# A change to a kernel

A Trainium2 kernel in Tile for eight cores. Each change is traced through the code before it is run; then its result is given, and at the end why.

## The inputs

From the reference program:

~~~python
kernel_name = 'mk_adaln_d1_jaxref_r4_e501ff'
_drawn_inputs = setup_float32
def setup_float32(seed: int=0):
    np.random.seed(seed)
    _w = jnp.asarray
    def _L0_attn_setup():
        import jax, jax.numpy as jnp
        import numpy as np
        N_HEAD = 16
        key = jax.random.key(0)
        k1, k2, k3 = jax.random.split(key, 3)
        B, T, C = (4, 512, 512)
        x = jax.random.normal(k1, (B, T, C), dtype=jnp.float32)
        W_attn = jax.random.normal(k2, (3 * C, C), dtype=jnp.float32) * 0.02
        W_proj = jax.random.normal(k3, (C, C), dtype=jnp.float32) * 0.02
        return {'x': x, 'W_attn': W_attn, 'W_proj': W_proj}
    _L0_attn_in = _L0_attn_setup()
    def _L0_ffn_setup():
        import jax, jax.numpy as jnp
        import numpy as np
        B, P = (32, 64)
        DIMS = [512, 1024, 1024, 512]
        key = jax.random.key(0)
        ks = jax.random.split(key, 7)
        def lin(k, fan_out, fan_in):
            s = 1.0 / np.sqrt(fan_in)
            return jax.random.uniform(k, (fan_out, fan_in), jnp.float32, -s, s)
        return {'classifier_input': jax.random.normal(ks[0], (B, P, DIMS[0]), jnp.float32), 'W1': lin(ks[1], DIMS[1], DIMS[0]), 'b1': jax.random.uniform(ks[2], (DIMS[1],), jnp.float32, -0.02, 0.02), 'W2': lin(ks[3], DIMS[2], DIMS[1]), 'b2': jax.random.uniform(ks[4], (DIMS[2],), jnp.float32, -0.02, 0.02), 'W3': lin(ks[5], DIMS[3], DIMS[2]), 'b3': jax.random.uniform(ks[6], (DIMS[3],), jnp.float32, -0.02, 0.02)}
    _L0_ffn_in = _L0_ffn_setup()
    _L0_c = _w((lambda *s: np.random.randn(*s).astype(np.float32) * 0.05)(8, 512))
    _L0_wmod = _w((lambda *s: np.random.randn(*s).astype(np.float32) * 0.05)(512, 6 * 512) * 512 ** (-0.5))
    _d = {'L0_attn_x': _L0_attn_in['x'], 'L0_attn_W_attn': _L0_attn_in['W_attn'], 'L0_attn_W_proj': _L0_attn_in['W_proj'], 'L0_ffn_W1': _L0_ffn_in['W1'], 'L0_ffn_b1': _L0_ffn_in['b1'], 'L0_ffn_W2': _L0_ffn_in['W2'], 'L0_ffn_b2': _L0_ffn_in['b2'], 'L0_ffn_W3': _L0_ffn_in['W3'], 'L0_ffn_b3': _L0_ffn_in['b3'], 'L0_c': _L0_c, 'L0_wmod': _L0_wmod}
    _x0 = _d['L0_attn_x']
    _d['L0_attn_x'] = jax.random.normal(jax.random.fold_in(jax.random.key(0), 1), (8, 512, 512), dtype=_x0.dtype)
    del _x0
    return _d
def setup_float32(seed=0):
    import zlib
    import numpy as np
    out = dict(_drawn_inputs(seed))
    spreads = {}
    factors = {'L0_attn_W_attn': 8.0,
     'L0_attn_W_proj': 8.0,
     'L0_ffn_W1': 10.56,
     'L0_ffn_b1': 64.0,
     'L0_ffn_b2': 64.0,
     'L0_ffn_b3': 63.723,
     'L0_ffn_W2': 2.973}
    for name, (base, spread) in spreads.items():
        noise = np.random.default_rng([zlib.crc32(name.encode()), seed]).standard_normal(out[name].shape)
        drawn = base * np.exp(spread * noise) if base else spread * noise
        out[name] = jnp.asarray(drawn.astype(out[name].dtype))
    for name, factor in factors.items():
        out[name] = (out[name] * factor).astype(out[name].dtype)
    return out
def setup_inputs():
    return {k: jnp.asarray(v).astype(jnp.bfloat16) for k, v in setup_float32(0).items()}
~~~

## The kernel

This version passes the check below.

~~~python
import concourse.bass as bass
import concourse.tile as tile
from concourse import mybir
from concourse.libnrt import PhysicalAddress, TRN2_NUM_CORES_PER_NODE
from concourse.replica_groups import (
    get_dma_mask_from_physical,
    logical_to_physical_core_id,
)
F32 = mybir.dt.float32
BF16 = mybir.dt.bfloat16
ALU = mybir.AluOpType
ACT = mybir.ActivationFunctionType
AX = mybir.AxisListType
ENG = mybir.EngineType
P = 128
BATCH = ("core_a", "core_b", "hbm")
NG = {0: 4, 1: 2, 2: 1, 3: 1}
SCALE = float(32.0 ** -0.5)
GAP = object()
def input_shard_spec():
    return {
        "L0_attn_x": (BATCH, None, None),
        "L0_c": (BATCH, None),
    }
def rank0_route(arm):
    node, rank = arm.pa.node_id, arm.logical % 8
    mine = arm.logical % TRN2_NUM_CORES_PER_NODE
    phys0 = logical_to_physical_core_id(mine - rank, node)
    me = logical_to_physical_core_id(mine, node)
    target = PhysicalAddress.from_phys(phys0, node_id=node)
    mask = get_dma_mask_from_physical(me, phys0)
    return rank, target.pnc, target.rid, mask
def kernel(tc, ins, outs):
    nc = tc.nc
    x = ins["L0_attn_x"][0]
    c = ins["L0_c"]
    wat, wpr = ins["L0_attn_W_attn"], ins["L0_attn_W_proj"]
    w1, w2, w3 = ins["L0_ffn_W1"], ins["L0_ffn_W2"], ins["L0_ffn_W3"]
    b1, b2, b3 = ins["L0_ffn_b1"], ins["L0_ffn_b2"], ins["L0_ffn_b3"]
    wmod = ins["L0_wmod"]
    out = outs[0]
    V, S, G, T = nc.vector, nc.scalar, nc.gpsimd, nc.tensor
    from contextlib import ExitStack
    with ExitStack() as ctx:
        cp = ctx.enter_context(tc.sbuf_pool(name="const", bufs=1))
        wk = ctx.enter_context(tc.sbuf_pool(name="work", bufs=2))
        ps = ctx.enter_context(tc.psum_pool(name="ps", bufs=5))
        pg = ctx.enter_context(tc.psum_pool(name="pg", bufs=3))
        S.preload_act_table_set("natural_log_exp_and_others")
        c_sb = cp.tile([4, P], BF16, name="c_sb")
        nc.sync.dma_start(out=c_sb[:], in_=c[0, :].rearrange("(k p) -> k p", p=P))
        x_sb = cp.tile([P, 4, 512], BF16, name="x_sb")
        for i in range(4):
            nc.sync.dma_start(out=x_sb[:, i, :], in_=x[i * P:(i + 1) * P, :])
        wm = cp.tile([P, 4, 3072], BF16, name="wm")
        wmr = wmod.rearrange("(k p) j -> p k j", p=P)
        nc.sync.dma_start(out=wm[:, :, 0:1024], in_=wmr[:, :, 0:1024])
        waT = cp.tile([P, 4, 1536], BF16, name="waT")
        wpT = cp.tile([P, 4, 512], BF16, name="wpT")
        w1T = cp.tile([P, 4, 1024], BF16, name="w1T")
        w2T = cp.tile([P, 8, 1024], BF16, name="w2T")
        w3T = cp.tile([P, 8, 512], BF16, name="w3T")
        for f in range(3):
            nc.sync.dma_start_transpose(
                out=waT[:, :, f * 512:(f + 1) * 512], in_=wat[f * 512:(f + 1) * 512, :])
        b_sb = cp.tile([20, P], BF16, name="b_sb")
        nc.sync.dma_start(out=b_sb[0:8, :], in_=b1.rearrange("(k p) -> k p", p=P))
        nc.sync.dma_start(out=b_sb[8:16, :], in_=b2.rearrange("(k p) -> k p", p=P))
        nc.sync.dma_start(out=b_sb[16:20, :], in_=b3.rearrange("(k p) -> k p", p=P))
        nc.sync.dma_start(out=wm[:, :, 1024:3072], in_=wmr[:, :, 1024:3072])
        nc.sync.dma_start_transpose(out=wpT[:], in_=wpr[:, :])
        for f in range(2):
            nc.sync.dma_start_transpose(
                out=w1T[:, :, f * 512:(f + 1) * 512], in_=w1[f * 512:(f + 1) * 512, :])
        for f in range(4):
            nc.sync.dma_start_transpose(
                out=w2T[:, :, f * 256:(f + 1) * 256], in_=w2[f * 256:(f + 1) * 256, :])
        for f in range(2):
            nc.sync.dma_start_transpose(
                out=w3T[:, :, f * 256:(f + 1) * 256], in_=w3[f * 256:(f + 1) * 256, :])
        ident = cp.tile([P, P], BF16, name="ident")
        G.memset(ident[:], 0.0)
        G.affine_select(out=ident[:], in_=ident[:], compare_op=ALU.not_equal, fill=1.0,
                        base=0, pattern=[[-1, P]], channel_multiplier=1)
        mhalf = cp.tile([P, 4], F32, name="mhalf")
        G.memset(mhalf[:], -0.5)
        ones = cp.tile([P, P], BF16, name="ones")
        V.memset(ones[:], 1.0)
        M = []
        for i in range(4):
            m = cp.tile([P, P], BF16, name=f"M{i}")
            V.memset(m[:], 0.0)
            M.append(m)
        cc2 = wk.tile([4, 2, P], F32, name="cc2")
        V.tensor_scalar(out=cc2[:, 0, :], in0=c_sb[:], scalar1=0.0, scalar2=None, op0=ALU.min)
        V.tensor_scalar(out=cc2[:, 1, :], in0=c_sb[:], scalar1=0.0, scalar2=-2.0, op0=ALU.max, op1=ALU.mult)
        V.tensor_tensor(out=cc2[:, 1, :], in0=cc2[:, 1, :], in1=c_sb[:], op=ALU.add)
        ce = wk.tile([4, 2, P], F32, name="ce")
        S.activation(ce[:], cc2[:], ACT.Exp)
        th = wk.tile([4, P], F32, name="th")
        V.tensor_scalar(out=th[:], in0=ce[:, 1, :], scalar1=1.0, scalar2=None, op0=ALU.add)
        V.reciprocal(out=th[:], in_=th[:])
        V.tensor_tensor(out=th[:], in0=th[:], in1=ce[:, 0, :], op=ALU.mult)
        V.tensor_tensor(out=th[:], in0=th[:], in1=c_sb[:], op=ALU.mult)
        scp = pg.tile([P, 3, 4], BF16, name="scp", tag="g")
        for q in range(3):
            part = wk.tile([4, P], BF16, name="part", bufs=3)
            V.tensor_copy(out=part[:], in_=th[:])
            T.transpose(scp[:, q, :], part[:], ident[0:4, 0:4])
            if q < 2:
                V.tensor_tensor(out=th[:], in0=th[:], in1=part[:], op=ALU.subtract)
        sc = cp.tile([P, 3, 4], BF16, name="sc")
        V.tensor_copy(out=sc[:], in_=scp[:])
        md = cp.tile([P, 24], F32, name="md")
        def mod_cols(j0, j1):
            mp = pg.tile([P, j1 - j0, 3], F32, name="mp", tag="g")
            for j in range(j0, j1):
                for k in range(4):
                    T.matmul(mp[:, j - j0, :], lhsT=wm[:, k, j * P:(j + 1) * P],
                             rhs=sc[:, :, k], start=(k == 0), stop=(k == 3))
            V.tensor_reduce(out=md[:, j0:j1], in_=mp[:], axis=AX.X, op=ALU.add)
        def layernorm(src, dst, w):
            n = len(src)
            st = wk.tile([P, n, 6], F32, name="st" + w)
            mv = wk.tile([P, n, 2], F32, name="mv" + w)
            for k in range(n):
                V.bn_stats(out=st[:, k, :], in_=src[k])
                V.bn_aggr(out=mv[:, k, :], in_=st[:, k, :])
            ve = wk.tile([P, n], F32, name="ve" + w)
            V.tensor_scalar(out=ve[:], in0=mv[:, :, 1], scalar1=1e-5, scalar2=None, op0=ALU.add)
            rs = wk.tile([P, n], F32, name="rs" + w)
            G.tensor_tensor(out=rs[:], in0=ve[:], in1=mhalf[:, 0:n], op=ALU.pow)
            for k in range(n):
                V.tensor_scalar(out=dst[k], in0=src[k], scalar1=mv[:, k, 0:1], scalar2=rs[:, k:k + 1],
                                op0=ALU.subtract, op1=ALU.mult)
        xn = cp.tile([P, 4, 512], BF16, name="xn")
        for i in (0, 2):
            layernorm([x_sb[:, i, :], x_sb[:, i + 1, :]], [xn[:, i, :], xn[:, i + 1, :]], "1")
        mod_cols(0, 8)
        V.tensor_scalar(out=md[:, 4:8], in0=md[:, 4:8], scalar1=1.0, scalar2=None, op0=ALU.add)
        h1T = cp.tile([P, 4, 512], BF16, name="h1T")
        for ct in range(4):
            tp = ps.tile([P, 512], BF16, name="tp", tag="s")
            for i in range(4):
                T.transpose(tp[:, i * P:(i + 1) * P], xn[:, i, ct * P:(ct + 1) * P], ident[:])
            if ct % 2:
                S.activation(h1T[:, ct, :], tp[:], ACT.Identity, bias=md[:, ct:ct + 1], scale=md[:, 4 + ct:5 + ct])
            else:
                V.tensor_scalar(out=h1T[:, ct, :], in0=tp[:], scalar1=md[:, 4 + ct:5 + ct],
                                scalar2=md[:, ct:ct + 1], op0=ALU.mult, op1=ALU.add)
        maskn = cp.tile([P, P], F32, name="maskn")
        G.memset(maskn[:], 0.0)
        G.affine_select(out=maskn[:], in_=maskn[:], compare_op=ALU.is_ge, fill=-1e30,
                        base=0, pattern=[[-1, P]], channel_multiplier=1)
        maskT = cp.tile([P, P], BF16, name="maskT")
        G.memset(maskT[:], 0.0)
        G.affine_select(out=maskT[:], in_=maskT[:], compare_op=ALU.is_ge, fill=-1e30,
                        base=0, pattern=[[1, P]], channel_multiplier=-1)
        sel4 = cp.tile([P, 4], BF16, name="sel4")
        G.memset(sel4[:], 0.0)
        for r in range(4):
            G.affine_select(out=sel4[:], in_=sel4[:], compare_op=ALU.not_equal, fill=-1.0,
                            base=-32 * r, pattern=[[-1, 4]], channel_multiplier=1)
        sel = cp.tile([P, 4, P], BF16, name="sel")
        G.tensor_copy(out=sel[:], in_=sel4[:, :, None].to_broadcast([P, 4, P]))
        QT = cp.tile([P, 4, 512], BF16, name="QT")
        KT = cp.tile([P, 4, 512], BF16, name="KT")
        vsb = cp.tile([P, 4, 512], BF16, name="vsb")
        def qk(g):
            for ft, dst in ((g, QT), (4 + g, KT)):
                qp = pg.tile([P, 512], F32, name="qp", tag="g")
                for ct in range(4):
                    T.matmul(qp[:], lhsT=waT[:, ct, ft * P:(ft + 1) * P], rhs=h1T[:, ct, :],
                             start=(ct == 0), stop=(ct == 3))
                    if ct < 3:
                        yield 0.27
                evac(dst[:, g, :], qp[:])
                yield 0.27
        def vproj(i):
            vp = pg.tile([P, 512], F32, name="vp", tag="g")
            for ct in range(4):
                T.matmul(vp[:], lhsT=h1T[:, ct, i * P:(i + 1) * P], rhs=waT[:, ct, 1024:1536],
                         start=(ct == 0), stop=(ct == 3))
                if ct < 3:
                    yield 0.27
            evac(vsb[:, i, :], vp[:])
            yield 0.27
        flip = [0]
        def evac(dst, src):
            flip[0] ^= 1
            if flip[0]:
                S.activation(dst, src, ACT.Copy)
            else:
                V.tensor_copy(out=dst, in_=src)
        gb_sb = cp.tile([P, 3, 512], BF16, name="gb_sb")
        wpS = cp.tile([P, 4, 512], BF16, name="wpS")
        w3S = cp.tile([P, 8, 512], BF16, name="w3S")
        w1S = cp.tile([P, 4, 1024], BF16, name="w1S")
        bT = cp.tile([P, 20], F32, name="bT")
        b1T = cp.tile([P, 8], F32, name="b1T")
        def fold_gates():
            bp = pg.tile([P, 20], BF16, name="bp", tag="g")
            T.transpose(bp[:], b_sb[:], ident[0:20, 0:20])
            V.tensor_copy(out=bT[:], in_=bp[:])
            yield 0.1
            for half in (0, 1):
                mp = pg.tile([P, 8, 3], F32, name="mp", tag="g")
                j0 = 8 + 8 * half
                for j in range(j0, j0 + 8):
                    for k in range(4):
                        T.matmul(mp[:, j - j0, :], lhsT=wm[:, k, j * P:(j + 1) * P],
                                 rhs=sc[:, :, k], start=(k == 0), stop=(k == 3))
                    if j % 4 == 3:
                        yield 0.5
                V.tensor_reduce(out=md[:, j0:j0 + 8], in_=mp[:], axis=AX.X, op=ALU.add)
            V.tensor_scalar(out=md[:, 16:20], in0=md[:, 16:20], scalar1=1.0, scalar2=None, op0=ALU.add)
            gate = cp.tile([P, 12], F32, name="gate")
            for o, j in ((0, 8), (4, 20)):
                ab = wk.tile([P, 4], F32, name="ab")
                V.tensor_scalar(out=ab[:], in0=md[:, j:j + 4], scalar1=-1.0, scalar2=0.25, op0=ALU.mult, op1=ALU.max)
                V.tensor_tensor(out=ab[:], in0=ab[:], in1=md[:, j:j + 4], op=ALU.max)
                sg = wk.tile([P, 4], F32, name="sg")
                V.tensor_scalar(out=sg[:], in0=md[:, j:j + 4], scalar1=0.0, scalar2=2.0, op0=ALU.is_ge, op1=ALU.mult)
                V.scalar_tensor_tensor(out=gate[:, o:o + 4], in0=sg[:], scalar=-1.0, in1=ab[:], op0=ALU.add, op1=ALU.mult)
            V.tensor_tensor(out=gate[:, 8:12], in0=gate[:, 4:8], in1=bT[:, 16:20], op=ALU.mult)
            dgs = []
            for q in range(3):
                for ct in range(4):
                    dg = wk.tile([P, P], BF16, name="dg", bufs=12)
                    V.tensor_scalar(out=dg[:], in0=ident[:], scalar1=gate[:, q * 4 + ct:q * 4 + ct + 1], scalar2=None, op0=ALU.mult)
                    dgs.append(dg)
            yield GAP
            for q in range(3):
                gp = pg.tile([P, 512], F32, name="gp", tag="g")
                for ct in range(4):
                    T.matmul(gp[:, ct * P:(ct + 1) * P], lhsT=ones[:], rhs=dgs[q * 4 + ct][:], start=True, stop=True)
                S.activation(gb_sb[:, q, :], gp[:], ACT.Copy)
                if q == 0:
                    G.tensor_tensor(out=wpS[:], in0=wpT[:], in1=gb_sb[:, 0:1, :].to_broadcast([P, 4, 512]), op=ALU.mult)
                yield 0.27
        def fold_w1():
            for ct in range(4):
                V.tensor_scalar(out=w1S[:, ct, :], in0=w1T[:, ct, :], scalar1=md[:, 16 + ct:17 + ct], scalar2=None, op0=ALU.mult)
            sbr = wk.tile([P, 4], BF16, name="sbr")
            V.tensor_copy(out=sbr[:], in_=md[:, 12:16])
            b1p = pg.tile([P, 8], F32, name="b1p", tag="g")
            for ft in range(8):
                for ct in range(4):
                    T.matmul(b1p[:, ft:ft + 1], lhsT=w1T[:, ct, ft * P:(ft + 1) * P], rhs=sbr[:, ct:ct + 1],
                             start=(ct == 0), stop=(ct == 3))
                if ft % 4 == 3:
                    yield 0.5
            V.tensor_tensor(out=b1T[:], in0=b1p[:], in1=bT[:, 0:8], op=ALU.add)
            for hh in range(2):
                G.tensor_tensor(out=w3S[:, hh * 4:hh * 4 + 4, :], in0=w3T[:, hh * 4:hh * 4 + 4, :],
                                in1=gb_sb[:, 1:2, :].to_broadcast([P, 4, 512]), op=ALU.mult)
        aT = [cp.tile([P, 4, P], BF16, name=f"aT{i}") for i in range(4)]
        def att_scores(i, g0, rs):
            ng = NG[i]
            tiles = {r: ps.tile([P, ng, (i + 1) * P], F32, name="sq", tag="s") for r in rs}
            for gi in range(ng):
                for r in rs:
                    pr = slice(32 * r, 32 * r + 32)
                    T.matmul(tiles[r][:, gi, :], lhsT=QT[pr, g0 + gi, i * P:(i + 1) * P],
                             rhs=KT[pr, g0 + gi, 0:(i + 1) * P], start=True, stop=True)
            for r in rs:
                dgb = tiles[r][:, :, i * P:(i + 1) * P]
                V.tensor_tensor(out=dgb, in0=dgb, in1=maskn[:, None, :].to_broadcast([P, ng, P]), op=ALU.add)
                V.tensor_reduce(out=M[i][:, 32 * r + g0:32 * r + g0 + ng], in_=tiles[r][:], axis=AX.X, op=ALU.max)
        def att_max(i):
            mp = ps.tile([P, P], BF16, name="mtp", tag="s")
            T.transpose(mp[:], M[i][:], ident[:])
            mT = wk.tile([P, P], BF16, name="mT", bufs=3)
            V.tensor_copy(out=mT[:], in_=mp[:])
            return mT
        def att_probs(i, g0, mT):
            ng, n = NG[i], i + 1
            tiles = [ps.tile([P, ng, n, P], F32, name="sk", tag="s") for r in range(4)]
            for r in range(4):
                T.matmul(tiles[r][:, :, i, :], lhsT=ident[:], rhs=maskT[:, None, :].to_broadcast([P, ng, P]),
                         start=True, stop=False, skip_group_check=True)
            for gi in range(ng):
                for j in range(n):
                    for r in range(4):
                        pr = slice(32 * r, 32 * r + 32)
                        T.matmul(tiles[r][:, gi, j, :], lhsT=KT[pr, g0 + gi, j * P:(j + 1) * P],
                                 rhs=QT[pr, g0 + gi, i * P:(i + 1) * P],
                                 start=False, stop=False, skip_group_check=True)
            for gi in range(ng):
                for r in range(4):
                    pr = slice(32 * r, 32 * r + 32)
                    T.matmul(tiles[r][:, gi, :, :], lhsT=sel[pr, g0 + gi, :],
                             rhs=mT[pr, None, :].to_broadcast([32, n, P]),
                             start=False, stop=(gi == ng - 1), skip_group_check=True)
            PT = wk.tile([P, 4, ng, n, P], BF16, name="PT")
            for r in range(4):
                S.activation(PT[:, r], tiles[r][:], ACT.Exp, scale=SCALE)
            return PT
        def att_out(i, g0, PT):
            ng, n = NG[i], i + 1
            nsub = min(ng, 2)
            for s0 in range(0, ng, nsub):
                av = pg.tile([P, 2, nsub, P], F32, name="av", tag="g")
                for kind in (1, 0):
                    for gi in range(nsub):
                        for j in range(n):
                            for r in range(4):
                                h = (g0 + s0 + gi) * 4 + r
                                lhsT = ones[:, 0:32] if kind else vsb[:, j, h * 32:(h + 1) * 32]
                                T.matmul(av[32 * r:32 * r + 32, kind, gi, :], lhsT=lhsT,
                                         rhs=PT[:, r, s0 + gi, j, :], start=(j == 0), stop=(j == n - 1))
                rec = wk.tile([P, nsub, P], F32, name="rec")
                S.activation(rec[:], av[:, 1], ACT.Ln)
                S.activation(rec[:], rec[:], ACT.Exp, scale=-1.0)
                V.tensor_tensor(out=aT[i][:, g0 + s0:g0 + s0 + nsub, :], in0=av[:, 0], in1=rec[:], op=ALU.mult)
        res = cp.tile([P, 4, 512], BF16, name="res")
        land = cp.tile([P, 7, 4, 512], BF16, name="land")
        def tail(i):
            yp = pg.tile([P, 512], F32, name="yp", tag="g")
            for ct in range(4):
                T.matmul(yp[:], lhsT=aT[i][:, ct, :], rhs=wpS[:, ct, :], start=(ct == 0), stop=(ct == 3))
            x1 = wk.tile([P, 512], BF16, name="x1")
            V.tensor_tensor(out=x1[:], in0=yp[:], in1=x_sb[:, i, :], op=ALU.add)
            st = wk.tile([P, 6], F32, name="st2")
            V.bn_stats(out=st[:], in_=x1[:])
            mv = wk.tile([P, 2], F32, name="mv2")
            V.bn_aggr(out=mv[:], in_=st[:])
            ve = wk.tile([P, 1], F32, name="ve2")
            V.tensor_scalar(out=ve[:], in0=mv[:, 1:2], scalar1=1e-5, scalar2=None, op0=ALU.add)
            rs = wk.tile([P, 1], F32, name="rs2")
            G.tensor_tensor(out=rs[:], in0=ve[:], in1=mhalf[:, 0:1], op=ALU.pow)
            xb = cp.tile([P, 512], F32, name=f"x1b{i}")
            G.tensor_tensor(out=xb[:], in0=x1[:], in1=gb_sb[:, 2, :], op=ALU.add)
            yield 1.05
            yield GAP
            yield GAP
            xn2 = wk.tile([P, 512], BF16, name="xn2")
            V.tensor_scalar(out=xn2[:], in0=x1[:], scalar1=mv[:, 0:1], scalar2=rs[:], op0=ALU.subtract, op1=ALU.mult)
            tp2 = pg.tile([P, 4, P], BF16, name="tp2", tag="g")
            for ct in range(4):
                T.transpose(tp2[:, ct, :], xn2[:, ct * P:(ct + 1) * P], ident[:])
            h2 = wk.tile([P, 4, P], BF16, name="h2")
            S.activation(h2[:], tp2[:], ACT.Copy)
            yield 0.27
            yield GAP
            g1 = wk.tile([P, 8, P], BF16, name="g1")
            g2 = wk.tile([P, 8, P], BF16, name="g2")
            for w, nk, src, dst, bt, b0 in ((w1S, 4, h2, g1, b1T, 0), (w2T, 8, g1, g2, bT, 8)):
                for f0 in (0, 4):
                    fp = pg.tile([P, 4, P], F32, name="fp", tag="g")
                    for f in range(4):
                        for ct in range(nk):
                            T.matmul(fp[:, f, :], lhsT=w[:, ct, (f0 + f) * P:(f0 + f + 1) * P], rhs=src[:, ct, :],
                                     start=(ct == 0), stop=(ct == nk - 1))
                        if f < 3:
                            yield 0.07 * nk
                    for f in range(4):
                        d, sr = dst[:, f0 + f, :], fp[:, f, :]
                        bias = bt[:, b0 + f0 + f:b0 + f0 + f + 1]
                        if f0:
                            V.tensor_scalar(out=d, in0=sr, scalar1=bias, scalar2=0.0, op0=ALU.add, op1=ALU.max)
                        else:
                            S.activation(d, sr, ACT.Relu, bias=bias)
                    yield 0.07 * nk
                yield GAP
            op = pg.tile([P, 512], F32, name="op", tag="g")
            for ct in range(8):
                T.matmul(op[:], lhsT=g2[:, ct, :], rhs=w3S[:, ct, :], start=(ct == 0), stop=(ct == 7))
                if ct < 7:
                    yield 0.27
            V.tensor_tensor(out=res[:, i, :], in0=op[:], in1=xb[:], op=ALU.add)
            yield 0.27
        queue = []
        def fill(budget):
            while queue and budget > 0:
                c = next(queue[0], None)
                if c is None:
                    queue.pop(0)
                elif c is GAP:
                    return
                else:
                    budget -= c
        def run(gen):
            for _ in gen:
                pass
        steps = [(i, g0) for i in (3, 2, 1, 0) for g0 in range(0, 4, NG[i])]
        need = {g: qk(g) for g in (2, 3)}
        more = {0: [need[2], need[3]], 1: [fold_gates()], 2: [fold_w1()]}
        with tc.manual_schedule(engines={ENG.PE, ENG.Activation, ENG.DVE}):
            run(qk(0))
            att_scores(*steps[0], (0, 1))
            att_scores(*steps[0], (2, 3))
            run(qk(1))
            for i in range(4):
                run(vproj(i))
            for n, st in enumerate(steps):
                nxt = steps[n + 1] if n + 1 < len(steps) else None
                queue.extend(more.get(n, []))
                mT = att_max(st[0])
                fill(0.3)
                PT = att_probs(*st, mT)
                fill(0.6)
                if nxt:
                    if nxt[0] == 3 and nxt[1] in need:
                        run(need[nxt[1]])
                    att_scores(*nxt, (0, 1))
                    fill(0.7)
                    att_scores(*nxt, (2, 3))
                fill(0.5)
                att_out(*st, PT)
                if st[1] + NG[st[0]] == 4:
                    queue.append(tail(st[0]))
                fill(0.5)
            live = list(queue)
            while live:
                for gen in list(live):
                    while True:
                        c = next(gen, None)
                        if c is None:
                            live.remove(gen)
                        if c is None or c is GAP:
                            break
        with tc.collective(replica_groups=[list(range(8))], shared_outs=[land[:]], sems=4) as cc:
            for arm in tc.SwitchCoreId([ENG.Pool, ENG.SP]):
                rank, pnc, rid, mask = rank0_route(arm)
                if rank:
                    for i in range(4):
                        cc.remote_dma(land[:, rank - 1, i, :], res[:, i, :], remote_sem=cc.sems[i],
                                      pid=pnc, routing_id=rid, dma_engine_mask=mask)
                else:
                    cc.wait_entry_barrier(synchronizes=[land[:]])
                    total = 0
                    for r in range(1, 8):
                        src = logical_to_physical_core_id((arm.logical % TRN2_NUM_CORES_PER_NODE) + r, arm.pa.node_id)
                        me = logical_to_physical_core_id(arm.logical % TRN2_NUM_CORES_PER_NODE, arm.pa.node_id)
                        total += get_dma_mask_from_physical(src, me).bit_count()
                    for i in range(4):
                        nc.sync.dma_start(out=out[0, i * P:(i + 1) * P, :], in_=res[:, i, :])
                    for i in range(4):
                        cc.wait_inc(cc.sems[i], total, acquire=[land[:, :, i, :]])
                        nc.sync.dma_start(
                            out=out[1:8, i * P:(i + 1) * P, :].rearrange("b p o -> p b o"), in_=land[:, :, i, :])
~~~

## The check

Each version is built for the chip and then run in the instruction-level simulator with its race detector on. The run must end, and the outputs must be finite and agree with the reference within bounds. A version can fail by a data race, a semaphore race, a deadlock, NaN or inf, wrong values, a read of memory that it has not written, or a refusal by the build. The simulator fills memory that was never written with NaN and refuses most reads of bytes that still belong to an earlier tile. Tile gives a tile its slot at its first write; tiles of one tag take their slots in the order in which the code first writes them, while other ready work may be reordered; a deadlock over slots is found when the kernel is built. The race detector takes semaphore waits and drains, with what follows from them, as order. Queue order serves between TensorE's matmuls and transposes, except in the row-tile case below; on another engine it does not order a compute instruction's write after an earlier compute instruction's read, whatever the distance. It also counts as data races, when nothing orders them, two engines on one PSUM bank and 32-partition quadrant, reads included; two matmuls from different row tiles of one tiling mode into one bank and quadrant; and two Pool instructions in which different Q7 cores both read or both write the same 16 partitions, the cores being counted from each operand's start partition. A wait on an engine's compute instruction covers its earlier compute instructions. Most reads of SBUF or PSUM bytes last written under another tensor's name are refused, padding included.

## Change 1, to the kernel above

~~~diff
--- before.py
+++ after.py
@@ -47,9 +47,9 @@
         ps = ctx.enter_context(tc.psum_pool(name="ps", bufs=5))
         pg = ctx.enter_context(tc.psum_pool(name="pg", bufs=3))
         S.preload_act_table_set("natural_log_exp_and_others")
+        x_sb = cp.tile([P, 4, 512], BF16, name="x_sb")
         c_sb = cp.tile([4, P], BF16, name="c_sb")
-        nc.sync.dma_start(out=c_sb[:], in_=c[0, :].rearrange("(k p) -> k p", p=P))
-        x_sb = cp.tile([P, 4, 512], BF16, name="x_sb")
+        S.dma_start(out=c_sb[:], in_=c[0, :].rearrange("(k p) -> k p", p=P))
         for i in range(4):
             nc.sync.dma_start(out=x_sb[:, i, :], in_=x[i * P:(i + 1) * P, :])
         wm = cp.tile([P, 4, 3072], BF16, name="wm")
@@ -60,9 +60,8 @@
         w1T = cp.tile([P, 4, 1024], BF16, name="w1T")
         w2T = cp.tile([P, 8, 1024], BF16, name="w2T")
         w3T = cp.tile([P, 8, 512], BF16, name="w3T")
-        for f in range(3):
-            nc.sync.dma_start_transpose(
-                out=waT[:, :, f * 512:(f + 1) * 512], in_=wat[f * 512:(f + 1) * 512, :])
+        for f0, f1 in ((0, 256), (512, 768), (1024, 1536), (256, 512), (768, 1024)):
+            nc.sync.dma_start_transpose(out=waT[:, :, f0:f1], in_=wat[f0:f1, :])
         b_sb = cp.tile([20, P], BF16, name="b_sb")
         nc.sync.dma_start(out=b_sb[0:8, :], in_=b1.rearrange("(k p) -> k p", p=P))
         nc.sync.dma_start(out=b_sb[8:16, :], in_=b2.rearrange("(k p) -> k p", p=P))
@@ -82,6 +81,15 @@
         G.memset(ident[:], 0.0)
         G.affine_select(out=ident[:], in_=ident[:], compare_op=ALU.not_equal, fill=1.0,
                         base=0, pattern=[[-1, P]], channel_multiplier=1)
+        zero = cp.tile([P, 512], BF16, name="zero")
+        V.memset(zero[:], 0.0)
+        warm = ps.tile([P, 512], F32, name="warm", tag="s")
+        for k in range(14):
+            T.matmul(warm[:], lhsT=zero[:, 0:P], rhs=zero[:], start=True, stop=True)
+        eps = cp.tile([P, 1], F32, name="eps")
+        V.memset(eps[:], 1e-5)
+        one = cp.tile([P, 1], F32, name="one")
+        V.memset(one[:], 1.0)
         mhalf = cp.tile([P, 4], F32, name="mhalf")
         G.memset(mhalf[:], -0.5)
         ones = cp.tile([P, P], BF16, name="ones")
@@ -91,24 +99,22 @@
             m = cp.tile([P, P], BF16, name=f"M{i}")
             V.memset(m[:], 0.0)
             M.append(m)
-        cc2 = wk.tile([4, 2, P], F32, name="cc2")
-        V.tensor_scalar(out=cc2[:, 0, :], in0=c_sb[:], scalar1=0.0, scalar2=None, op0=ALU.min)
-        V.tensor_scalar(out=cc2[:, 1, :], in0=c_sb[:], scalar1=0.0, scalar2=-2.0, op0=ALU.max, op1=ALU.mult)
-        V.tensor_tensor(out=cc2[:, 1, :], in0=cc2[:, 1, :], in1=c_sb[:], op=ALU.add)
-        ce = wk.tile([4, 2, P], F32, name="ce")
-        S.activation(ce[:], cc2[:], ACT.Exp)
+        ca = wk.tile([4, P], F32, name="ca")
+        S.activation(ca[:], c_sb[:], ACT.Abs)
+        S.activation(ca[:], ca[:], ACT.Exp, scale=-1.0)
+        S.activation(ca[:], ca[:], ACT.Ln, bias=one[0:4, :])
         th = wk.tile([4, P], F32, name="th")
-        V.tensor_scalar(out=th[:], in0=ce[:, 1, :], scalar1=1.0, scalar2=None, op0=ALU.add)
-        V.reciprocal(out=th[:], in_=th[:])
-        V.tensor_tensor(out=th[:], in0=th[:], in1=ce[:, 0, :], op=ALU.mult)
-        V.tensor_tensor(out=th[:], in0=th[:], in1=c_sb[:], op=ALU.mult)
+        G.tensor_scalar(out=th[:], in0=c_sb[:], scalar1=0.0, scalar2=None, op0=ALU.min)
+        G.tensor_tensor(out=th[:], in0=th[:], in1=ca[:], op=ALU.subtract)
+        S.activation(th[:], th[:], ACT.Exp)
+        G.tensor_tensor(out=th[:], in0=th[:], in1=c_sb[:], op=ALU.mult)
         scp = pg.tile([P, 3, 4], BF16, name="scp", tag="g")
         for q in range(3):
             part = wk.tile([4, P], BF16, name="part", bufs=3)
-            V.tensor_copy(out=part[:], in_=th[:])
+            G.tensor_copy(out=part[:], in_=th[:])
             T.transpose(scp[:, q, :], part[:], ident[0:4, 0:4])
             if q < 2:
-                V.tensor_tensor(out=th[:], in0=th[:], in1=part[:], op=ALU.subtract)
+                G.tensor_tensor(out=th[:], in0=th[:], in1=part[:], op=ALU.subtract)
         sc = cp.tile([P, 3, 4], BF16, name="sc")
         V.tensor_copy(out=sc[:], in_=scp[:])
         md = cp.tile([P, 24], F32, name="md")
@@ -126,10 +132,9 @@
             for k in range(n):
                 V.bn_stats(out=st[:, k, :], in_=src[k])
                 V.bn_aggr(out=mv[:, k, :], in_=st[:, k, :])
-            ve = wk.tile([P, n], F32, name="ve" + w)
-            V.tensor_scalar(out=ve[:], in0=mv[:, :, 1], scalar1=1e-5, scalar2=None, op0=ALU.add)
             rs = wk.tile([P, n], F32, name="rs" + w)
-            G.tensor_tensor(out=rs[:], in0=ve[:], in1=mhalf[:, 0:n], op=ALU.pow)
+            S.activation(rs[:], mv[:, :, 1], ACT.Ln, bias=eps[:])
+            S.activation(rs[:], rs[:], ACT.Exp, scale=-0.5)
             for k in range(n):
                 V.tensor_scalar(out=dst[k], in0=src[k], scalar1=mv[:, k, 0:1], scalar2=rs[:, k:k + 1],
                                 op0=ALU.subtract, op1=ALU.mult)
@@ -148,10 +153,11 @@
             else:
                 V.tensor_scalar(out=h1T[:, ct, :], in0=tp[:], scalar1=md[:, 4 + ct:5 + ct],
                                 scalar2=md[:, ct:ct + 1], op0=ALU.mult, op1=ALU.add)
-        maskn = cp.tile([P, P], F32, name="maskn")
+        maskn = cp.tile([P, 512], BF16, name="maskn")
         G.memset(maskn[:], 0.0)
-        G.affine_select(out=maskn[:], in_=maskn[:], compare_op=ALU.is_ge, fill=-1e30,
+        G.affine_select(out=maskn[:, 384:512], in_=maskn[:, 384:512], compare_op=ALU.is_ge, fill=-1e30,
                         base=0, pattern=[[-1, P]], channel_multiplier=1)
+        junk = cp.tile([P, 512], BF16, name="junk")
         maskT = cp.tile([P, P], BF16, name="maskT")
         G.memset(maskT[:], 0.0)
         G.affine_select(out=maskT[:], in_=maskT[:], compare_op=ALU.is_ge, fill=-1e30,
@@ -213,36 +219,39 @@
                     if j % 4 == 3:
                         yield 0.5
                 V.tensor_reduce(out=md[:, j0:j0 + 8], in_=mp[:], axis=AX.X, op=ALU.add)
-            V.tensor_scalar(out=md[:, 16:20], in0=md[:, 16:20], scalar1=1.0, scalar2=None, op0=ALU.add)
+            G.tensor_scalar(out=md[:, 16:20], in0=md[:, 16:20], scalar1=1.0, scalar2=None, op0=ALU.add)
             gate = cp.tile([P, 12], F32, name="gate")
             for o, j in ((0, 8), (4, 20)):
                 ab = wk.tile([P, 4], F32, name="ab")
-                V.tensor_scalar(out=ab[:], in0=md[:, j:j + 4], scalar1=-1.0, scalar2=0.25, op0=ALU.mult, op1=ALU.max)
-                V.tensor_tensor(out=ab[:], in0=ab[:], in1=md[:, j:j + 4], op=ALU.max)
+                G.tensor_scalar(out=ab[:], in0=md[:, j:j + 4], scalar1=-1.0, scalar2=0.25, op0=ALU.mult, op1=ALU.max)
+                G.tensor_tensor(out=ab[:], in0=ab[:], in1=md[:, j:j + 4], op=ALU.max)
                 sg = wk.tile([P, 4], F32, name="sg")
-                V.tensor_scalar(out=sg[:], in0=md[:, j:j + 4], scalar1=0.0, scalar2=2.0, op0=ALU.is_ge, op1=ALU.mult)
-                V.scalar_tensor_tensor(out=gate[:, o:o + 4], in0=sg[:], scalar=-1.0, in1=ab[:], op0=ALU.add, op1=ALU.mult)
-            V.tensor_tensor(out=gate[:, 8:12], in0=gate[:, 4:8], in1=bT[:, 16:20], op=ALU.mult)
+                G.tensor_scalar(out=sg[:], in0=md[:, j:j + 4], scalar1=0.0, scalar2=2.0, op0=ALU.is_ge, op1=ALU.mult)
+                G.tensor_scalar(out=sg[:], in0=sg[:], scalar1=-1.0, scalar2=None, op0=ALU.add)
+                G.tensor_tensor(out=gate[:, o:o + 4], in0=sg[:], in1=ab[:], op=ALU.mult)
+            G.tensor_tensor(out=gate[:, 8:12], in0=gate[:, 4:8], in1=bT[:, 16:20], op=ALU.mult)
             dgs = []
             for q in range(3):
                 for ct in range(4):
                     dg = wk.tile([P, P], BF16, name="dg", bufs=12)
-                    V.tensor_scalar(out=dg[:], in0=ident[:], scalar1=gate[:, q * 4 + ct:q * 4 + ct + 1], scalar2=None, op0=ALU.mult)
+                    G.tensor_scalar(out=dg[:], in0=ident[:], scalar1=gate[:, q * 4 + ct:q * 4 + ct + 1], scalar2=None, op0=ALU.mult)
                     dgs.append(dg)
-            yield GAP
+            for k in range(5):
+                yield GAP
             for q in range(3):
                 gp = pg.tile([P, 512], F32, name="gp", tag="g")
                 for ct in range(4):
                     T.matmul(gp[:, ct * P:(ct + 1) * P], lhsT=ones[:], rhs=dgs[q * 4 + ct][:], start=True, stop=True)
                 S.activation(gb_sb[:, q, :], gp[:], ACT.Copy)
-                if q == 0:
-                    G.tensor_tensor(out=wpS[:], in0=wpT[:], in1=gb_sb[:, 0:1, :].to_broadcast([P, 4, 512]), op=ALU.mult)
                 yield 0.27
+                yield GAP
+            for ct in range(4):
+                V.tensor_tensor(out=wpS[:, ct, :], in0=wpT[:, ct, :], in1=gb_sb[:, 0, :], op=ALU.mult)
         def fold_w1():
-            for ct in range(4):
-                V.tensor_scalar(out=w1S[:, ct, :], in0=w1T[:, ct, :], scalar1=md[:, 16 + ct:17 + ct], scalar2=None, op0=ALU.mult)
             sbr = wk.tile([P, 4], BF16, name="sbr")
             V.tensor_copy(out=sbr[:], in_=md[:, 12:16])
+            for k in range(2):
+                yield GAP
             b1p = pg.tile([P, 8], F32, name="b1p", tag="g")
             for ft in range(8):
                 for ct in range(4):
@@ -251,6 +260,9 @@
                 if ft % 4 == 3:
                     yield 0.5
             V.tensor_tensor(out=b1T[:], in0=b1p[:], in1=bT[:, 0:8], op=ALU.add)
+            for ct in range(4):
+                yield GAP
+                V.tensor_scalar(out=w1S[:, ct, :], in0=w1T[:, ct, :], scalar1=md[:, 16 + ct:17 + ct], scalar2=None, op0=ALU.mult)
             for hh in range(2):
                 G.tensor_tensor(out=w3S[:, hh * 4:hh * 4 + 4, :], in0=w3T[:, hh * 4:hh * 4 + 4, :],
                                 in1=gb_sb[:, 1:2, :].to_broadcast([P, 4, 512]), op=ALU.mult)
@@ -264,9 +276,11 @@
                     T.matmul(tiles[r][:, gi, :], lhsT=QT[pr, g0 + gi, i * P:(i + 1) * P],
                              rhs=KT[pr, g0 + gi, 0:(i + 1) * P], start=True, stop=True)
             for r in rs:
-                dgb = tiles[r][:, :, i * P:(i + 1) * P]
-                V.tensor_tensor(out=dgb, in0=dgb, in1=maskn[:, None, :].to_broadcast([P, ng, P]), op=ALU.add)
-                V.tensor_reduce(out=M[i][:, 32 * r + g0:32 * r + g0 + ng], in_=tiles[r][:], axis=AX.X, op=ALU.max)
+                for gi in range(ng):
+                    w = (i + 1) * P
+                    V.tensor_tensor_reduce(
+                        out=junk[:, 0:w], in0=tiles[r][:, gi, :], in1=maskn[:, 512 - w:512], scale=1.0, scalar=-3.0e38,
+                        op0=ALU.add, op1=ALU.max, accum_out=M[i][:, 32 * r + g0 + gi:32 * r + g0 + gi + 1])
         def att_max(i):
             mp = ps.tile([P, P], BF16, name="mtp", tag="s")
             T.transpose(mp[:], M[i][:], ident[:])
@@ -385,7 +399,7 @@
                 pass
         steps = [(i, g0) for i in (3, 2, 1, 0) for g0 in range(0, 4, NG[i])]
         need = {g: qk(g) for g in (2, 3)}
-        more = {0: [need[2], need[3]], 1: [fold_gates()], 2: [fold_w1()]}
+        more = {0: [need[2], need[3], fold_gates(), fold_w1()]}
         with tc.manual_schedule(engines={ENG.PE, ENG.Activation, ENG.DVE}):
             run(qk(0))
             att_scores(*steps[0], (0, 1))
~~~

### Trace

1. Hunks in order.
- `c_sb` is loaded by `S.dma_start`; `x_sb` is declared first.
- The three `waT` transposes become five.
- New `zero`, `warm` (tag "s"), `eps`, `one`.
- The SiLU block: `cc2`/`ce` go, `ca` comes, `th` and `part` move to Pool.
- `layernorm` loses `ve` and the Pool `pow`; it gains Ln and Exp on ScalarE.
- `maskn` becomes bf16 [P,512]; new `junk`.
- `fold_gates`: small arithmetic and `dg` move to Pool, more GAPs, `wpS` on VectorE per `ct`.
- `fold_w1`: `w1S` writes come after `b1T`, with GAPs.
- `att_scores`: `tensor_tensor_reduce` replaces add plus reduce.
- `more` puts all four generators at step 0.

2. Loads. The ranges (0,256), (512,768), (1024,1536), (256,512), (768,1024) cover 0 to 1536 once each, and `out=waT[:, :, f0:f1]` uses the same indices as the rows of `wat`. All transposes remain on `nc.sync`. The ACT-issued load of `c_sb` is a plain copy; the Trainium skill's DMA page restricts two transposing streams but says a transpose beside ordinary DMAs needs nothing. Tile makes the readers of `c_sb` wait for it.

3. `warm`. Fourteen matmuls write one bank, [P,512] F32 = 2048 bytes, each `start=True`, K=128, one row tile, so queue order serves. `zero` is filled by `V.memset` first. Nothing reads `warm`, so it frees its slot after the last matmul; the five "s" slots then serve `tp` and later tiles. No tile reads old bytes there, since `tp` and the later tiles are written in full before they are read.

4. SiLU. `ca` = |c|, exp(-|c|), then Ln(1·x + `one`) = ln(1+e^-|c|). `th` = min(c,0) - ca; its exp is sigmoid(c) for both signs: c=-2 gives exp(-2)/(1+e^-2). Multiplying by `c_sb` gives silu. `one[0:4, :]` is [4,1] F32 and written. The Ln argument lies in (1,2], so there is no infinity. Pool touches SBUF only, at partitions 0 to 3, all of core 0, so no two cores meet. Does the loop overwrite `th` before `part` has read it? Both are Pool instructions on one tile, and Tile tracks WAR there and emits the wait. `part` has three buffers for three trips.

5. `layernorm`. `rs` = exp(-0.5·ln(var+1e-5)), with `eps` filled by VectorE; `mv[:, :, 1]` and `rs` are both [P,2]. The in-place Exp on `rs` is a tracked dependency. `mhalf` is still written for the tails.

6. Mask. The triangle occupies columns 384 to 511, the rest is 0. With w=(i+1)·128, `maskn[:, 512 - w:512]` is w wide and its last 128 columns meet the diagonal block: i=3 takes 0:512, i=1 takes 256:512, i=0 takes 384:512. bf16 holds -1e30 in range.

7. `tensor_tensor_reduce`. One PSUM input, `tiles[r][:, gi, :]`, and one SBUF input, which is legal for VectorE. Output `junk[:, 0:w]` is SBUF, finite. `accum_out` is column 32r+g0+gi of `M[i]`: i=3 writes one column per r, i=0 four, the same columns as before. Untouched columns keep the memset zero. Is a bf16 accumulator output a low-precision accumulation? The reduction is `ALU.max`, which adds no rounding error, and the removed `tensor_reduce` also wrote bf16 `M` with max. The printed lines do not show the builder's check for this instruction; it stays a residual risk. The bf16 maximum shifts numerator and denominator alike, so rounding cancels. `junk` is rewritten by one engine, never read, and its WAW is tracked.

8. PSUM conflicts in scores. Each r has its own tile in its own bank, and VectorE reads after the matmuls by the tile dependency. Removing the in-place PSUM write removes accesses only.

9. `fill` trips. There are five fills a step. Step 0: qk(2) gives 2+3+3 = 8 yields, qk(3) 2+2. Step 1: qk(3) 2 then 2, the gates generator yields 0.1; third fill two 0.5 yields, fourth one, fifth one. `run(need[2])` in step 1 is already exhausted, and qk(3) ends before step 2 needs it.
Step 2: reduce, gate and `dg`, first GAP; the remaining four fills take GAPs 2 to 5.
Step 3: q=0, q=1, q=2, one per fill; the fourth writes `wpS`, starts `fold_w1`, emits `sbr` and a GAP; the fifth is its second GAP.
Step 4: `b1p` halves in two fills, `b1T`, a GAP, then `w1S` 0, 1, 2.
Step 5, first fill: `w1S` 3, `w3S`, end, and only then tail(3), queued in step 3, begins.
So could a tail read `wpS`, `w1S` or `gb_sb` unwritten through the final round-robin? No: the queue is FIFO until the folds are gone at step 5 of 0 to 10.

10. Tag "g", three slots. The second `mp` is open across `att_out` of step 1: mp plus one `av` is two. In step 0 the open `qp` plus one `av` is two. `b1p` is open only over `att_probs`, which uses "s". Each `gp` is copied out before its yield. No engine is asked to wait for a release behind itself.

11. Pool in `fold_gates`. All operands are SBUF from partition 0: `md`, `gate`, `bT`, `ident`, `ab`, `sg`, `dg`; none is PSUM. The split of `scalar_tensor_tensor` into -1 then multiply keeps (2·[g>=0]-1)·ab. `md[:, 16:20]` gets its +1 before `w1S` reads it. Twelve `dg` tiles fit `bufs=12`; `ab` and `sg` have two trips and two buffers. Pool depends on earlier VectorE work, and PE waits for `dg` later, so there is no cycle.

12. Space. Growth: `zero` 1024, `junk` 1024, `maskn` 512, `ca` 2×512, small scalars. Removed: `cc2` and `ce`, 2×1024 each, 4096 together, and the small `ve`. The total falls slightly.

13. Weighing. No step left a fault. The riskiest new access is the bf16 `accum_out` on `M[i]`; `op1=ALU.max` and the same dtype for max before the change close it as far as the print allows. A pass is expected.

Verdict before the run: it passes the check (chance of passing: 80 in 100).

### Result

The version was refused by the build.

~~~text
AssertionError: tensor_tensor on nc.gpsimd: max with in0 dt.float32, in1 dt.float32 and out dt.float32 has no Pool-engine datapath: with a floating-point out the Pool engine runs only pow, or add, subtract and mult on floating-point inputs (neuron-cc: NCC_IBIR766 "the Pool engine only supports pow/add/subtract/mult for float TensorTensor", or NCC_IXCG966 / NCC_IXCG083 when in0 is a 32- or 64-bit integer); use nc.vector.tensor_tensor
~~~

## Trying a fix

The message refuses a `tensor_tensor` on `nc.gpsimd` with `max`, where in0, in1 and out are all float32: with a floating-point output the Pool engine runs only pow, or add, subtract and mult. The only Pool `tensor_tensor` with `max` printed is `G.tensor_tensor(out=ab[:], in0=ab[:], in1=md[:, j:j + 4], op=ALU.max)` in `fold_gates`; `ab` and `md` are F32. The change moved it from V to G. Step 11 looked only at memory space and partitions, not at the operation. The other printed Pool `tensor_tensor` lines use add, subtract, mult or pow. A repair that stays on Pool needs max(|g|, 0.25) without a two-tensor maximum. The sign `sg` is already computed, and g times `sg` is |g|; a scalar maximum finishes it. Moving the line back to V would also serve, but would put a Pool round trip in VectorE's fixed order.

~~~diff
--- before.py
+++ after.py
@@ -224,9 +224,9 @@
             for o, j in ((0, 8), (4, 20)):
                 ab = wk.tile([P, 4], F32, name="ab")
-                G.tensor_scalar(out=ab[:], in0=md[:, j:j + 4], scalar1=-1.0, scalar2=0.25, op0=ALU.mult, op1=ALU.max)
-                G.tensor_tensor(out=ab[:], in0=ab[:], in1=md[:, j:j + 4], op=ALU.max)
                 sg = wk.tile([P, 4], F32, name="sg")
                 G.tensor_scalar(out=sg[:], in0=md[:, j:j + 4], scalar1=0.0, scalar2=2.0, op0=ALU.is_ge, op1=ALU.mult)
                 G.tensor_scalar(out=sg[:], in0=sg[:], scalar1=-1.0, scalar2=None, op0=ALU.add)
+                G.tensor_tensor(out=ab[:], in0=sg[:], in1=md[:, j:j + 4], op=ALU.mult)
+                G.tensor_scalar(out=ab[:], in0=ab[:], scalar1=0.25, scalar2=None, op0=ALU.max)
                 G.tensor_tensor(out=gate[:, o:o + 4], in0=sg[:], in1=ab[:], op=ALU.mult)
             G.tensor_tensor(out=gate[:, 8:12], in0=gate[:, 4:8], in1=bT[:, 16:20], op=ALU.mult)
~~~

With `sg` equal to 1 or -1, `sg` times g is exactly |g|, so `ab` and `gate` keep their values, and every Pool `tensor_tensor` is now add, subtract, mult or pow. Tile sizes and counts are unchanged. The scalar maximum has the form of the `th` minimum, which the build had already passed. Still unseen are the `is_ge` scalar form on Pool and the bf16 `accum_out` of `tensor_tensor_reduce`; either could be refused next, so a pass is likely but not certain. Chance of passing: 72 in 100.

The patched version passed the check.

The run confirms that the version builds and passes with the signed product and the scalar maximum; the Pool `is_ge` form and the bf16 `accum_out` passed too. It was not run on a chip. The patch cures the fault for the check and keeps the gate arithmetic on Pool; `ab` now waits for `sg`. One "only" is false: step 11 also checked "The split of `scalar_tensor_tensor`", buffer counts and cycles. The bf16 `accum_out` was not "still unseen" either: `att_scores(*steps[0], (0, 1))` is called before `fold_gates` first runs, so the builder had taken that instruction before it refused the Pool max.

## Why change 1 failed

The deciding rule is the builder's, as the message states it: on Pool, which operations a `tensor_tensor` may use depends on the form and the dtype. Before the change both maxima of the gate block ran on VectorE, and no Pool `tensor_tensor` used max. The patched version passes with a Pool `tensor_scalar` max, so the limit on `tensor_tensor` did not reach that form in this build.

On a chip. The build refuses this version, so no program exists and nothing reaches a chip.

The trace in hindsight. Step 11 opens with "All operands are SBUF from partition 0 ... none is PSUM"; it goes on to values, order and buffers but never asks whether each `op=` exists on Pool for F32. The line and the F32 declarations are printed; the refusal itself takes knowledge of the builder's rule. Step 7 spent its doubt on `accum_out`, which the patched version keeps and which passed.

Step 13 repeats the error of step 11 when it says "No step left a fault". In step 9, "five fills a step" is loose, since the last step has no `nxt` and so four fills, on which nothing turns.

To carry over. When a change moves elementwise work from VectorE to Pool, check each instruction's form, operation and dtype together: a floating-point `tensor_tensor` on Pool builds only with pow, add, subtract or mult, so a two-tensor max is refused even where its operands are all in SBUF.
